# A change to a kernel

A Trainium2 kernel in Tile. Each change is traced through the code before it is run; then its result is given, and at the end why.

## The inputs

The reference program's inputs, by name, type and shape:

~~~text
x: float32 [8, 112, 512]
ctx_2048: float32 [8, 375, 512]
L0_attn_W_Q: float32 [16, 128, 512]
L0_attn_W_K: float32 [16, 128, 512]
L0_attn_W_V: float32 [16, 128, 512]
L0_attn_W_O: float32 [16, 512, 128]
L0_xattn_Wq: float32 [512, 512]
L0_xattn_Wg: float32 [512, 512]
L0_xattn_bg: float32 [512]
L0_xattn_Wkv: float32 [1024, 512]
L0_xattn_Wo: float32 [512, 512]
L0_ffn_router_weight: float32 [8, 512]
L0_ffn_router_bias: float32 [8]
L0_ffn_gate_up_proj: float32 [8, 512, 1024]
L0_ffn_gate_up_proj_bias: float32 [8, 1024]
L0_ffn_down_proj: float32 [8, 512, 512]
L0_ffn_down_proj_bias: float32 [8, 512]
~~~

## The kernel

This version passes the check below. Parts that the changes do not touch are left out, as marked.

~~~python
import itertools
import math
from contextlib import ExitStack
import concourse.bass as bass
import concourse.tile as tile
from concourse import mybir
from concourse._compat import with_exitstack
from concourse.masks import make_block_diagonal, make_identity
F32 = mybir.dt.float32
AF = mybir.ActivationFunctionType
I32 = mybir.dt.int32
U32 = mybir.dt.uint32
ALU = mybir.AluOpType
AX = mybir.AxisListType
ET = mybir.EngineType
ORDERED = {ET.PE, ET.DVE, ET.Activation, ET.SP}
P = 128
B, S, D = 8, 112, 512
T = B * S
NT = T // P
HALF = T // 2
C = D // P
NH, DH = 16, 128
G = 4
SC, NSC = 125, 3
XH = 32
E, I = 8, 512
W = 516
XF, XD, XS, XK = 512, 513, 514, 515
NB = T // P
NQ = 4
HB = P // 2
LISTS = ((5, slice(0, 3)), (6, slice(3, 5)), (NT, slice(13, 18)), (NT, slice(5, 13)))
EARLY, PAIRED, STEPS = 5, 13, 18
LATE = 5
LANES = [(s % NQ,) for s in range(EARLY)]
LANES += [((1, 2), (3, 0))[s % 2] for s in range(PAIRED - EARLY)]
LANES += [(1,), (2,), (3,), (0,), (1,)]
BIAS_AT = [0, 1, 2, 3, 0] + [1, 3] * 4 + [0, 2, 1, 3, 0]
LN_EPS = 1e-5
X_EPS = 1e-6
ALPHA, LIMIT = 1.702, 7.0
@with_exitstack
def decoder_layer(ctx: ExitStack, tc: tile.TileContext, t_in: dict, out: bass.AP):
    nc = tc.nc
    const = ctx.enter_context(tc.tile_pool(name="const", bufs=1))
    keep = ctx.enter_context(tc.tile_pool(name="keep", bufs=1))
    wts = ctx.enter_context(tc.tile_pool(name="wts", bufs=1))
    small = ctx.enter_context(tc.tile_pool(name="small", bufs=4))
    dram = ctx.enter_context(
        tc.tile_pool(name="dram", bufs=1, space=bass.MemoryType.DRAM)
    )
    psum = ctx.enter_context(
        tc.tile_pool(name="psum", bufs=4, space=bass.MemoryType.PSUM)
    )
    def bank(name: str, tag: str = "mm"):
        return psum.tile([P, 512], F32, tag=tag, name=name)
    slab = [wts.tile([P, C, 512], F32, name=f"slab{i}") for i in range(9)]
    def weights(which: str, i: int, at: int):
        w = slab[at]
        nc.sync.dma_start(out=w.rearrange("p c n -> p (c n)"), in_=t_in[which][i])
        return w
    xe = keep.tile([P, NT, W], F32, tag="xn", name="xn")
    xn = xe[:, :, :D]
    wv0 = slab[0]
    nc.scalar.dma_start(out=xn[:, 0, :], in_=t_in["x"][:P, :])
    for c in range(C):
        nc.sync.dma_start(out=wv0[:, c, :], in_=t_in["wv"][0][:, c * 512 : (c + 1) * 512])
    for t in range(1, NT):
        nc.sync.dma_start(out=xn[:, t, :], in_=t_in["x"][t * P : (t + 1) * P, :])
    ident = const.tile([P, P], F32, name="ident")
    make_identity(nc, ident)
    bdmask = const.tile([P, P], F32, name="bdmask")
    make_block_diagonal(nc, bdmask, XH)
    eps = const.tile([P, 1], F32, name="eps")
    nc.vector.memset(eps, LN_EPS)
    def counting(name: str, shape, pattern):
        c = const.tile(shape, F32, name=name)
        nc.gpsimd.iota(
            c,
            pattern=pattern,
            base=0,
            channel_multiplier=0,
            allow_small_or_imprecise_dtypes=True,
        )
        return c
    before = const.tile([P, P], F32, name="before")
    nc.gpsimd.memset(before, 1.0)
    nc.gpsimd.affine_select(
        out=before,
        in_=before,
# ... lines 92 to 97 left out
    allones = const.tile([P, P], F32, name="allones")
# ... lines 99 to 101 left out
    place = []
    for i, (_, at) in enumerate(LISTS[:-1]):
        n = at.stop - at.start
        place.append(counting(f"place{i}", [P, n, E], [[1, n], [0, E]]))
    pairs_ = const.tile([P, (PAIRED - EARLY) // 2, 2, E], F32, name="place_paired")
    for half in range(2):
        nc.gpsimd.iota(
            pairs_[half * HB : (half + 1) * HB],
            pattern=[[1, (PAIRED - EARLY) // 2], [PAIRED - EARLY, 2], [0, E]],
            base=half * (PAIRED - EARLY) // 2,
            channel_multiplier=0,
            allow_small_or_imprecise_dtypes=True,
        )
    place.append(pairs_.rearrange("p i q e -> p (i q) e"))
    nc.gpsimd.iota(
        xe[:, :, XK],
        pattern=[[P, NT]],
        base=0,
        channel_multiplier=1,
        allow_small_or_imprecise_dtypes=True,
    )
    upto = counting("upto", [P, NT + 1, E], [[0, NT + 1], [T, E]])
    store = dram.tile([(E * NB + 1) * P, W], F32, name="store")
    parts = dram.tile([2 * T + P, D], F32, name="parts")
# ... lines 126 to 135 left out
    flat = slab[7].rearrange("p c n -> p (c n)")
    gub, gubT = flat[:, : 16 * C], flat[: 16 * C, 512 : 512 + P]
    nc.scalar.dma_start(out=gub, in_=t_in["gub"])
    gubs = dram.tile([E, 2 * I], F32, name="gubs")
    def turn_biases():
        ps = bank("gubps", "aux")
        nc.tensor.transpose(ps[: 16 * C, :P], gub, ident)
        nc.scalar.copy(gubT, ps[: 16 * C, :P])
        nc.scalar.dma_start(
            out=gubs.rearrange("e (r p) -> (e r) p", p=P), in_=gubT
        )
    def clear(n: int):
        if n < E:
            part = store[n * T : (n + 1) * T, :].rearrange("(b p) w -> p b w", p=P)
            nc.sync.dma_start(
                out=part, in_=blank.unsqueeze(1).broadcast_to([P, NB, W])
            )
        else:
            nc.sync.dma_start(out=store[E * T :, :], in_=blank)
            nc.sync.dma_start(
                out=parts.rearrange("(n p) d -> p n d", p=P),
                in_=blank[:, :D].unsqueeze(1).broadcast_to([P, 2 * NT + 1, D]),
            )
# ... lines 159 to 171 left out
    closing = const.tile([P, 4, NT + LATE], F32, name="closing")
    def closing_stats(i: int, x):
        st = small.tile([P, 6], F32, tag="st", name=f"st_close_{i}")
        nc.vector.bn_stats(st, x)
        nc.vector.bn_aggr(closing[:, 0:2, i], st)
    def closing_roots(a: int, b: int):
        rstd = closing[:, 2, a:b]
        nc.scalar.activation(rstd, closing[:, 1, a:b], AF.Sqrt, bias=eps)
        nc.vector.reciprocal(rstd, rstd)
        nc.vector.scalar_tensor_tensor(
            closing[:, 3, a:b], closing[:, 0, a:b], -1.0, rstd, ALU.mult, ALU.mult
        )
    def closing_scale(i: int, x, by_act: bool):
        off, rstd = closing[:, 3, i : i + 1], closing[:, 2, i : i + 1]
        if by_act:
            nc.scalar.activation(x, x, AF.Identity, scale=rstd, bias=off)
        else:
            nc.vector.tensor_scalar(x, x, rstd, off, ALU.mult, ALU.add)
    def layernorm(t: int, name: str):
        st = small.tile([P, 6], F32, tag="st", name=f"st_{name}_{t}")
        nc.vector.bn_stats(st, xn[:, t, :])
        mv = small.tile([P, 2], F32, tag="mv", name=f"mv_{name}_{t}")
        nc.vector.bn_aggr(mv, st)
        sd = small.tile([P, 1], F32, tag="sd", name=f"sd_{name}_{t}")
        nc.scalar.activation(sd, mv[:, 1:2], AF.Sqrt, bias=eps)
        rstd = small.tile([P, 1], F32, tag="rstd", name=f"rstd_{name}_{t}")
        nc.vector.reciprocal(rstd, sd)
        nc.vector.tensor_scalar(
            xn[:, t, :], xn[:, t, :], mv[:, 0:1], rstd, ALU.subtract, ALU.mult
        )
    def feature_map(dst, ps, tmp):
        nc.vector.tensor_scalar_min(tmp, ps, 0.0)
        nc.scalar.activation(tmp, tmp, AF.Exp)
        nc.vector.scalar_tensor_tensor(dst, ps, 0.0, tmp, ALU.max, ALU.add)
    def project_and_add(aT, w, tag: str, tiles=range(NT), of="mm"):
        for t in tiles:
            ps = bank(f"{tag}_{t}", of)
            for c in range(C):
                nc.tensor.matmul(
                    ps,
                    aT[:, c, t * P : (t + 1) * P],
                    w[:, c, :],
                    start=(c == 0),
                    stop=(c == C - 1),
                )
            nc.vector.tensor_add(xn[:, t, :], xn[:, t, :], ps)
            yield t
    xT = keep.tile([P, C, T], F32, tag="xT", name="x0T")
    turned = transposing(xT, "x0T")
    with tc.tile_pool(name="att", bufs=2) as att:
        low, high = slice(0, C // 2), slice(C // 2, C)
        xs = keep.tile([P, 4, C // 2, HALF], F32, tag="big", name="xs", bufs=2)
        zT = keep.tile([P, G, T], F32, tag="big", name="zT", bufs=2)
# ... lines 225 to 227 left out
        v_buf = [att.tile([S, B, 512], F32, name=f"v{i}", bufs=1) for i in range(2)]
        def combine_tokens():
            b11, b12 = xT[:, low, :HALF], xT[:, low, HALF:]
            b21, b22 = xT[:, high, :HALF], xT[:, high, HALF:]
            nc.gpsimd.tensor_sub(xs[:, 2], b22, b12)
            nc.vector.tensor_sub(xs[:, 0], b12, b11)
            nc.vector.tensor_sub(xs[:, 1], b22, xs[:, 0])
            nc.vector.tensor_sub(xs[:, 3], b21, xs[:, 1])
        def combine_weights(out, w1, w2):
            nc.gpsimd.tensor_add(out[:, 0], w2[:, low], w2[:, high])
            nc.gpsimd.tensor_sub(out[:, 1], out[:, 0], w1[:, low])
            nc.gpsimd.tensor_sub(out[:, 2], w1[:, low], w2[:, low])
            nc.gpsimd.tensor_sub(out[:, 3], w1[:, high], out[:, 1])
# ... lines 241 to 245 left out
            def product(ps, a, b_, start: bool):
                for c in range(C // 2):
                    l, r = (b_, a) if turned_ else (a, b_)
                    nc.tensor.matmul(
                        ps[:rows, :n],
                        l[:, c, :],
                        r[:, c, :],
                        start=start and c == 0,
                        stop=c == C // 2 - 1,
                        skip_group_check=not start,
                    )
# ... lines 257 to 312 left out
        def project_qk(h: int, wq, wk, qk):
            hl = slice(h % G * DH, (h % G + 1) * DH)
            ws = att.tile([P, 4, C // 2, DH], F32, tag="ws", name=f"ws_{h}")
            combine_weights(ws, wq[:, :, hl], wk[:, :, hl])
            q, k = (att.tile([P, T], F32, tag=n, name=f"{n}_{h}") for n in "qk")
# ... lines 318 to 331 left out
        def patterns(h: int, qk):
            pats = []
            for half in range(2):
# ... lines 335 to 344 left out
                p = att.tile([S, 4, S], F32, tag="p", name=f"p_{h}_{half}", bufs=4)
# ... lines 346 to 360 left out
                nm = small.tile([S, 4], F32, tag="nm", name=f"nm_{h}_{half}")
# ... lines 362 to 364 left out
                rs = small.tile([S, 4], F32, tag="rs", name=f"rs_{h}_{half}")
# ... lines 366 to 370 left out
        def mix(h: int, pats):
            hl, v = h % G, v_buf[h // G % 2]
            for half, p in enumerate(pats):
# ... lines 374 to 378 left out
                pT = att.tile([S, HALF], F32, tag="pT", name=f"pT_{h}_{half}")
# ... lines 380 to 399 left out
        for h in range(NH + 1):
# ... lines 401 to 425 left out
            if h < NH:
                pats = patterns(h, qk)
            if h % G == 0 and h:
                if h == G:
                    ws = [slab[i].rearrange("p (a c) n -> p a c n", a=2) for i in (4, 5)]
                    nc.gpsimd.tensor_add(ws[0][:, 0], wv2[:, low], wv2[:, high])
                    nc.gpsimd.tensor_sub(ws[0][:, 1], ws[0][:, 0], wv1[:, low])
                    nc.vector.tensor_sub(ws[1][:, 0], wv1[:, low], wv2[:, low])
                    nc.vector.tensor_sub(ws[1][:, 1], wv1[:, high], ws[0][:, 1])
                    project_v_pair(1, wv1, wv2, [ws[0][:, 0], ws[0][:, 1], ws[1][:, 0], ws[1][:, 1]])
                elif h == 2 * G:
                    project_v(3, wv3)
                for t in project_and_add(zT, wo, f"ops_{h}"):
                    if h == NH:
                        layernorm(t, "ln1")
    rw = const.tile([P, C, E], F32, name="rw")
    nc.scalar.dma_start(out=rw.rearrange("p c e -> p (c e)"), in_=t_in["rw"])
    rb = const.tile([P, E], F32, name="rb")
    nc.scalar.dma_start(out=rb, in_=t_in["rb"].partition_broadcast(P))
    rows = const.tile([P, NT, 2], I32, name="rows")
    def route(t: int):
        x2T = side.tile([P, C, P], F32, tag="x2T", name=f"x2T_{t}")
        ps = bank(f"x2T_ps{t}", "aux")
# ... lines 449 to 459 left out
        def piece(name: str, n: int, dtype=F32):
            return small.tile([P, n], dtype, tag=name, name=f"{name}_{t}")
# ... lines 462 to 466 left out
        nc.vector.max_index(i8, m8, lg)
        i2 = piece("i2", 2)
        nc.vector.tensor_copy(i2, i8[:, :2])
        first, both = piece("first", E), piece("both", E)
        nc.vector.tensor_scalar(first, expert, i2[:, 0:1], None, ALU.is_equal)
        nc.vector.scalar_tensor_tensor(
            both, expert, i2[:, 1:2], first, ALU.is_equal, ALU.add
        )
        yield
        if t < LISTS[1][0] - 1:
            yield
        cps = bank(f"cps_{t}", "aux")
        nc.tensor.matmul(cps[:, :E], before, both, start=True, stop=True)
        nc.tensor.matmul(cps[:, E : 2 * E], allones, both, start=True, stop=True)
        at = piece("at", E)
        nc.vector.tensor_add(at, cps[:, :E], upto[:, t, :])
        nc.vector.tensor_add(upto[:, t + 1, :], cps[:, E : 2 * E], upto[:, t, :])
        where = piece("where", 2 * E)
        nc.vector.tensor_mul(where[:, :E], at, first)
        nc.vector.tensor_mul(where[:, E:], at, both)
        w2 = piece("w2", 2)
        nc.vector.tensor_reduce(
            w2, where.rearrange("p (k e) -> p k e", k=2), AX.X, ALU.add
        )
        nc.vector.tensor_copy(rows[:, t, 0:1], w2[:, 0:1])
# ... lines 492 to 501 left out
        for k in range(2):
            put = nc.gpsimd.indirect_dma_start(
                out=store,
                out_offset=bass.IndirectOffsetOnAxis(ap=rows[:, t, k : k + 1], axis=0),
                in_=xe[:, t, :],
                in_offset=None,
# ... lines 508 to 511 left out
    es = const.tile([P, STEPS], F32, name="es")
    eb = const.tile([P, 3, STEPS], I32, name="eb")
    taken = const.tile([P, len(LISTS) + 1, E + 1], F32, name="taken")
    nc.vector.memset(taken, 0.0)
    totals = {}
    def list_blocks(i: int):
        t, steps = LISTS[i]
        n = steps.stop - steps.start
        last = i == len(LISTS) - 1
        of_expert = 2 * NB if last else NB
        had = taken[:, i, :]
        def each(name: str):
            return const.tile([P, E], F32, name=f"{name}_{i}")
        def summed(out, e_last):
            nc.vector.tensor_reduce(out, e_last, AX.X, ALU.add)
            return out
        def per_step(e_row):
            return e_row.unsqueeze(1).broadcast_to([P, n, E])
        left, upto_e, jump = each("left"), each("upto_e"), each("jump")
        if not last:
            count = each("count")
            nc.vector.tensor_sub(count, upto[:, t, :], upto[:, 0, :])
            several = (False, True) if t == NT else (True,)
            for over_half in several:
                cmp = const.tile([P, E, NB], F32, name=f"cmp_{i}_{over_half}")
                if t == NT and over_half:
                    nc.vector.tensor_scalar_add(count, count, -float(HB))
                nc.vector.tensor_tensor(
                    cmp,
                    count.unsqueeze(2).broadcast_to([P, E, NB]),
                    blocks7,
                    ALU.is_gt if t == NT else ALU.is_ge,
                )
                totals[over_half] = summed(each(f"total{over_half}"), cmp if t == NT else cmp[:, :, 1:])
            nc.vector.tensor_sub(left, totals[True], had[:, :E])
        else:
# ... lines 548 to 550 left out
        nc.vector.tensor_tensor_scan(
            upto_e, allones[:, :E], left, 0.0, ALU.mult, ALU.add
        )
        past = const.tile([P, n, E], F32, name=f"past_{i}")
# ... lines 555 to 562 left out
        blk = const.tile([P, n], F32, name=f"blk_{i}")
# ... lines 564 to 569 left out
            def changed(now, then, half=None):
                on = slice(0, P) if half is None else slice(half * HB, (half + 1) * HB)
                a, b = es[on, now], es[on, then]
                nc.vector.tensor_tensor(
                    eb[on, 2, now], a, b.broadcast_to(a.shape), ALU.not_equal
                )
# ... lines 576 to 588 left out
    side = ctx.enter_context(tc.tile_pool(name="side", bufs=1))
    xblk = [side.tile([P, W], F32, name=f"xblk{i}") for i in range(NQ)]
    chains = []
    def tick():
        for chain in list(chains):
            if next(chain, "done") == "done":
                chains.remove(chain)
    def settle(n: int):
        while len(chains) > n:
            tick()
    with tc.tile_pool(name="cross", bufs=2) as cr:
# ... lines 600 to 607 left out
        bg = const.tile([P, C], F32, name="bg")
        nc.sync.dma_start(out=bg, in_=t_in["bg"])
        contexts = {}
        keys_of = [cr.tile([SC, NSC, 512], F32, name=f"kf{i}", bufs=1) for i in range(2)]
        values = [
            cr.tile([SC, NSC, NH, XH + 1], F32, name=f"values{i}", bufs=1) for i in range(2)
# ... lines 614 to 616 left out
        def load_context(b: int):
            cT = cr.tile([P, C, SC * NSC], F32, tag="cT", name=f"cT_{b}")
            nc.sync.dma_start(
                out=cT, in_=t_in["ctxT"][b].rearrange("(c p) s -> p c s", p=P)
            )
            contexts[b] = cT
# ... lines 623 to 630 left out
        def make_room(of_sums, of_ends):
            room["sums"] = [
                of_sums[:, i * 8 * SC : (i + 1) * 8 * SC].rearrange(
                    "p (a c n) -> p a c n", a=4, c=C // 2
                )
                for i in range(2)
            ]
            room["ends"] = [of_ends[:SC, i * 512 : (i + 1) * 512] for i in range(2)]
        def blocks_of(n: int):
            one, two = (contexts[b][:, :, sc * SC : (sc + 1) * SC] for b, sc in pairs[n])
            return one[:, low], two[:, low], one[:, high], two[:, high]
        def prepare_pair(n: int):
            if n < len(pairs):
                b11, b12, b21, b22 = blocks_of(n)
                t = room["sums"][n % 2]
                nc.gpsimd.tensor_sub(t[:, 0], b12, b11)
                nc.gpsimd.tensor_sub(t[:, 1], b22, t[:, 0])
                nc.gpsimd.tensor_sub(t[:, 2], b22, b12)
                nc.gpsimd.tensor_sub(t[:, 3], b21, t[:, 1])
        def project_pair(n: int):
# ... lines 651 to 654 left out
            def grouped(x):
                return x.rearrange("p (h e) -> p h e", h=NH)
            def product(ps, x, w, start: bool):
                for c in range(C // 2):
                    nc.tensor.matmul(
                        ps,
                        x[:, c, :],
                        w[:, c, :],
                        start=start and c == 0,
                        stop=c == C // 2 - 1,
                        skip_group_check=not start,
                    )
            def mapped(k, name: str):
                tmp = cr.tile([SC, 512], F32, tag="tmp", name=f"{name}_{n}")
                nc.vector.tensor_scalar_min(tmp, k, 0.0)
                nc.scalar.activation(tmp, tmp, AF.Exp)
                nc.vector.scalar_tensor_tensor(k, k, 0.0, tmp, ALU.max, ALU.add)
# ... lines 672 to 695 left out
        def summarize(b: int):
            kf, vs = keys_of[b % 2], values[b % 2]
            bdkv = cr.tile([P, C, P], F32, tag="bdkv", name=f"bdkv_{b}")
            bdks = cr.tile([P, C, P], F32, tag="bdks", name=f"bdks_{b}")
            ps = bank(f"sumps_{b}", "aux")
            sums = ps[:, : C * (XH + 1)].rearrange("p (g e) -> p g e", g=C)
            for g in range(C):
                for sc in range(NSC):
                    for j in range(C):
                        h = g * C + j
                        nc.tensor.matmul(
                            sums[j * XH : (j + 1) * XH, g, :],
                            kf[:, sc, h * XH : (h + 1) * XH],
                            vs[:, sc, h, :],
                            start=(sc == 0),
                            stop=(sc == NSC - 1),
                        )
            nc.vector.tensor_mul(
                bdks,
                bdmask.unsqueeze(1).broadcast_to([P, C, P]),
                sums[:, :, XH:].broadcast_to([P, C, P]),
            )
            nc.vector.tensor_mul(
                bdkv.rearrange("p g (j e) -> p g j e", j=C),
                bdmask.rearrange("p (j e) -> p j e", j=C)
                .unsqueeze(1)
                .broadcast_to([P, C, C, XH]),
                sums[:, :, :XH].unsqueeze(2).broadcast_to([P, C, C, XH]),
            )
            return bdkv, bdks
        def attend(b: int, bdkv, bdks, qf, gate):
            rows = slice(b * S, (b + 1) * S)
            dps = bank(f"dps_{b}", "aux")
            nps = bank(f"nps_{b}", "aux")
# ... lines 730 to 738 left out
            z = cr.tile([P, C, S], F32, tag="z", name=f"z_{b}")
# ... lines 740 to 756 left out
        xT = keep.tile([P, C, T], F32, tag="xT", name="x1T")
        for _ in transposing(xT, "x1T"):
            pass
        qf = keep.tile([P, C, T], F32, tag="big", name="qf", bufs=2)
        gate = keep.tile([P, C, T], F32, tag="big", name="gate", bufs=2)
        for n, w in (("xq", wxq), ("xg", wxg)):
            for g in range(C):
                for half in range(2):
                    cols = slice(half * HALF, (half + 1) * HALF)
                    ps = bank(f"{n}ps_{g}_{half}")
                    for c in range(C):
# ... lines 768 to 774 left out
                    if n == "xq":
                        tmp = cr.tile([P, HALF], F32, tag="tmp", name=f"qt_{g}_{half}")
                        feature_map(qf[:, g, cols], ps[:, :HALF], tmp)
                    else:
                        nc.scalar.activation(
                            gate[:, g, cols], ps[:, :HALF], AF.Sigmoid, bias=bg[:, g : g + 1]
                        )
        biases = keep.tile([P, NQ, 2 * I], F32, tag="xT", name="biases")
        free = biases.rearrange("p q n -> p (q n)")[:, 2 * I :]
        make_room(free, free[:, 16 * SC :])
        blocks = store.rearrange("(n p) w -> n p w", p=P)
        halves = store.rearrange("(n p) w -> n p w", p=HB)
        inside = "clamped where it is computed"
        def listed(what: int, s: int, half: int, engine, most: int):
            return nc.values_load(
                eb[half * HB : half * HB + 1, what, s : s + 1],
                engines=[engine],
                min_val=0,
                max_val=most,
                skip_runtime_bounds_check_because=inside,
            )
        def part_of(s: int, i: int):
            paired = len(LANES[s]) > 1
            if s >= PAIRED:
                return slice(0, P), LANES[s][0] in (0, 2)
            return (slice(i * HB, (i + 1) * HB) if paired else slice(0, P)), i
        experts_of = {}
        def fetch_inner(s: int, parts_=None):
            chosen = experts_of.setdefault(s, {})
            parts_ = range(len(LANES[s])) if parts_ is None else parts_
            for i in parts_:
                _, half = part_of(s, i)
                e = listed(0, s, half, ET.SP, E - 1)
                chosen[i] = e, listed(2, s, half, ET.SP, 1) if s >= EARLY else None
            for k, n in enumerate(("wg", "wu")):
                for i in parts_:
                    e, cond = chosen[i]
                    nc.sync.dma_start(
                        out=slab[3 * LANES[s][i] + k].rearrange("p c n -> p (c n)"),
                        in_=t_in[n][bass.ds(e, 1)].rearrange("o p n -> (o p) n"),
                        cond=cond,
                    )
            for i in parts_:
                on, _ = part_of(s, i)
                e, cond = chosen[i]
                if s >= PAIRED or (s < EARLY + 2 and i == 1):
                    cond = None
                nc.sync.dma_start(
                    out=biases[on, BIAS_AT[s], :],
                    in_=gubs[bass.ds(e, 1), :].broadcast_to([on.stop - on.start, 2 * I]),
                    cond=cond,
                )
        def fetch_down(s: int, parts_=None):
            for i in range(len(LANES[s])) if parts_ is None else parts_:
                e, cond = experts_of[s][i]
                nc.sync.dma_start(
                    out=slab[3 * LANES[s][i] + 2].rearrange("p c n -> p (c n)"),
                    in_=t_in["wd"][bass.ds(e, 1)].rearrange("o p n -> (o p) n"),
                    cond=cond,
                )
        downs = {}
        def fetch_down_bias(s: int):
            downs[s] = side.tile([P, D], F32, tag="down_bias", name=f"down_bias_{s}", bufs=2)
            for i, (e, _) in experts_of.pop(s).items():
                on, _ = part_of(s, i)
                nc.sync.dma_start(
                    out=downs[s][on],
                    in_=t_in["db"][bass.ds(e, 1), :].broadcast_to([on.stop - on.start, D]),
                )
        def fetch_tokens(s: int):
            xb = xblk[s % len(xblk)]
            paired = len(LANES[s]) > 1
            for i in range(len(LANES[s])):
                n = listed(1, s, i, ET.Pool, E * NB * (2 if paired else 1))
                if paired:
                    to, of = xb[i * HB : (i + 1) * HB], halves
                else:
                    to, of = xb, blocks
                nc.gpsimd.dma_start(
                    out=to, in_=of[bass.ds(n, 1)].rearrange("o p w -> (o p) w")
                )
            return xb
        def close(t: int):
            for _ in project_and_add(gate, wxo, "xops", (t,), "aux"):
                layernorm(t, "ln2")
            yield
            if t < LISTS[1][0] - 1:
                yield
            yield from route(t)
            if t == LISTS[0][0] - 1:
                list_blocks(0)
                fetch_inner(0)
                fetch_down(0)
                fetch_down_bias(0)
                ahead_x.extend(fetch_tokens(s) for s in range(3))
            elif t == LISTS[1][0] - 1:
                list_blocks(1)
                ahead_x.append(fetch_tokens(3))
            elif t == NT - 1:
                list_blocks(2)
                list_blocks(3)
        nums = const.tile([P, STEPS], I32, name="nums")
        keys = const.tile([P, STEPS], F32, name="keys")
        others = const.tile([P, LATE], I32, name="others")
        def transposed_block(name: str, src, pool, tag: str):
            ps = bank(f"{name}_ps", "aux")
            for c in range(C):
                nc.tensor.transpose(
                    ps[:, c * P : (c + 1) * P], src[:, c * P : (c + 1) * P], ident
                )
            out = pool.tile([P, C, P], F32, tag=tag, name=name)
            nc.scalar.copy(out.rearrange("p c n -> p (c n)"), ps)
            return out
        def start(s: int, *home):
            xb = ahead_x.pop(0)
            st = {"x": xb, "bias": biases[:, BIAS_AT[s], :]}
            st["bT"] = transposed_block(f"bT_{s}", xb, *home)
            nc.vector.tensor_copy(keys[:, s : s + 1], xb[:, XK : XK + 1])
            st["first"] = small.tile([P, 1], F32, tag="is_first", name=f"is_first_{s}")
            nc.vector.tensor_tensor(
                st["first"], xb[:, XF : XF + 1], es[:, s : s + 1], ALU.is_equal
            )
            st["score"] = small.tile([P, 1], F32, tag="score", name=f"score_{s}")
            nc.vector.scalar_tensor_tensor(
                st["score"],
                xb[:, XD : XD + 1],
                st["first"],
                xb[:, XS : XS + 1],
                ALU.mult,
                ALU.add,
            )
            st["num"] = nums[:, s : s + 1]
            nc.vector.scalar_tensor_tensor(
                st["num"], st["first"], float(T), xb[:, XK : XK + 1], ALU.mult, ALU.add
            )
            st["late"] = s - (STEPS - LATE)
            if st["late"] >= 0:
                at = small.tile([P, 1], F32, tag="other_at", name=f"other_at_{s}")
                nc.vector.scalar_tensor_tensor(
                    at, st["first"], -float(T), xb[:, XK : XK + 1], ALU.mult, ALU.add
                )
                st["other"] = others[:, st["late"] : st["late"] + 1]
                nc.vector.tensor_scalar(
                    st["other"], at, float(T), float(2 * T), ALU.add, ALU.min
                )
            return st
        prepare_pair(2)
        ahead_x = []
        in_order = ctx.enter_context(tc.manual_schedule(engines=ORDERED))
        for b in range(B):
            if b + 1 < B:
                ns = (3 * b // 2 + 2,) if b % 2 == 0 else (3 * (b + 1) // 2, 3 * (b + 1) // 2 + 1)
                work = itertools.chain.from_iterable(
                    itertools.chain(project_pair(n), (None,)) for n in ns
                )
            else:
                work = iter(())
                steps = [start(0, side, "bT")]
                fetch_inner(1)
                fetch_down(1)
                fetch_down_bias(1)
                fetch_inner(2)
            next(work, None)
            tick()
            sums = summarize(b)
            tick()
            if next(work, 0) is None:
                tick()
            attend(b, *sums, qf, gate)
            tick()
            if next(work, 0) is None:
                tick()
            if 0 < b < B - 1:
                chains.append(close(b - 1))
                tick()
            for _ in work:
# ... lines 951 to 953 left out
    with tc.tile_pool(name="moe", bufs=2, reuse_waits="tile") as moe:
        for tag in ("bT", "aT"):
            for i in range(2):
                moe.tile([P, C, P], F32, tag=tag, name=f"{tag}_{-1 - i}")
        slab.extend(
            moe.tile([P, C, 512], F32, name=f"slab{i}", bufs=1) for i in range(9, 12)
        )
        sums = keep.tile([P, C, T], F32, tag="big", name="sums", bufs=2)
        sums = sums.rearrange("p c n -> p (c n)")
        seconds = keep.tile([P, NT, D], F32, tag="big", name="seconds", bufs=2)
        def parts_of(s: int):
            n = P // len(LANES[s])
            return [(slice(i * n, (i + 1) * n), q) for i, q in enumerate(LANES[s])]
        def project(s: int, st, k: int):
            ps = bank(f"gups_{s}_{k}")
            for c in range(C):
                for rows_, q in parts_of(s):
                    nc.tensor.matmul(
                        ps[rows_],
                        st["bT"][:, c, rows_],
                        slab[3 * q + k][:, c, :],
                        start=(c == 0),
                        stop=(c == C - 1),
                    )
            a = moe.tile([P, I], F32, tag=f"gu{k}", name=f"gu_{s}_{k}")
            nc.vector.tensor_add(a, ps, st["bias"][:, k * I : (k + 1) * I])
            if k == 0:
                nc.vector.tensor_scalar_min(a, a, LIMIT)
                sg = moe.tile([P, I], F32, tag="sg", name=f"sg_{s}")
                nc.scalar.activation(sg, a, AF.Sigmoid, scale=ALPHA)
                st["g"], st["sg"] = a, sg
            else:
                nc.vector.tensor_scalar(a, a, LIMIT, -LIMIT, ALU.min, ALU.max)
                nc.vector.scalar_tensor_tensor(
                    st["g"], st["g"], st["score"], st["sg"], ALU.mult, ALU.mult
                )
                nc.vector.scalar_tensor_tensor(
                    st["g"], a, 1.0, st["g"], ALU.add, ALU.mult
                )
        def down(s: int, st):
            ps = bank(f"yps_{s}", "aux")
            for c in range(C):
                for rows_, q in parts_of(s):
                    nc.tensor.matmul(
                        ps[rows_],
                        st["aT"][:, c, rows_],
                        slab[3 * q + 2][:, c, :],
                        start=(c == 0),
                        stop=(c == C - 1 and s < STEPS - 1),
                    )
            if s == STEPS - 1:
                finish(ps, st)
                return
            y = moe.tile([P, D], F32, tag="y", name=f"y_{s}")
            nc.vector.scalar_tensor_tensor(
                y, downs.pop(s), st["score"], ps, ALU.mult, ALU.add
            )
            add_token(y, st)
            st["y"] = y
            if s < STEPS - 2:
                nc.gpsimd.indirect_dma_start(
                    out=parts,
                    out_offset=bass.IndirectOffsetOnAxis(ap=st["num"], axis=0),
                    in_=y,
                    in_offset=None,
                )
            if s == STEPS - LATE - 1:
                for t in range(NT):
                    for k, to in ((1, xn), (0, seconds)):
                        nc.sync.dma_start(
                            out=to[:, t, :],
                            in_=parts[k * T + t * P : k * T + (t + 1) * P, :],
                        )
            if STEPS - LATE - 1 <= s < STEPS - 2:
                gather(steps[s + 1])
            if s == STEPS - 3:
                gather(steps[s + 2])
        def add_token(y, st):
            nc.vector.scalar_tensor_tensor(
                y, st["x"][:, :D], st["first"], y, ALU.mult, ALU.add
            )
        def gather(st):
            st["sum"] = sums[:, st["late"] * D : (st["late"] + 1) * D]
            nc.gpsimd.indirect_dma_start(
                out=st["sum"],
                out_offset=None,
                in_=parts,
                in_offset=bass.IndirectOffsetOnAxis(ap=st["other"], axis=0),
            )
        def write(st):
            i = st["late"]
            put = nc.gpsimd.indirect_dma_start(
                out=out,
                out_offset=bass.IndirectOffsetOnAxis(ap=places[:, i : i + 1], axis=0),
                in_=st["sum"],
                in_offset=None,
                bounds_check=T - 1,
                oob_is_err=False,
            )
            if i:
                tc.declare_no_dep(put.ins, group="late", reason="rows differ")
            tc.add_to_no_dep_group("late", put.ins)
        def close_tiles():
            for t in range(NT):
                nc.vector.tensor_add(xn[:, t, :], xn[:, t, :], seconds[:, t, :])
                closing_stats(t, xn[:, t, :])
                if t % 2:
                    yield
            closing_stats(NT, steps[STEPS - LATE]["sum"])
            yield
            closing_roots(0, NT + 1)
            yield
            for t in range(NT):
                closing_scale(t, xn[:, t, :], t % 2 == 0)
                nc.sync.dma_start(out=out[t * P : (t + 1) * P, :], in_=xn[:, t, :])
                if t % 3 == 2:
                    yield
            closing_scale(NT, steps[STEPS - LATE]["sum"], False)
        def close_steps(*several):
            late = [(NT + s - (STEPS - LATE), steps[s]) for s in several]
            for i, st in late:
                closing_stats(i, st["sum"])
            closing_roots(late[0][0], late[-1][0] + 1)
            for i, st in late:
                closing_scale(i, st["sum"], False)
        again = small.tile([P, LATE], F32, tag="again", name="again", bufs=1)
        nc.vector.memset(again, 0.0)
        places = small.tile([P, LATE], I32, tag="places", name="places", bufs=1)
        diag = sums[:, LATE * D + 4 * P : LATE * D + 5 * P]
        def find_again(j: int):
            a = STEPS - LATE
            n = j - a
            ps = bank(f"keys_{j}", "aux")
            nc.tensor.matmul(ps[:, :P], allones, diag, start=True, stop=True)
            same = sums[:, LATE * D : LATE * D + n * P].rearrange("p (i k) -> p i k", i=n)
            nc.vector.tensor_tensor(
                same,
                ps[:, :P].unsqueeze(1).broadcast_to([P, n, P]),
                keys[:, a:j].unsqueeze(2).broadcast_to([P, n, P]),
                ALU.is_equal,
            )
            twice = small.tile([P, LATE], F32, tag="twice", name=f"twice_{j}")
            nc.vector.tensor_reduce(twice[:, :n], same, AX.X, ALU.add)
            nc.vector.tensor_add(again[:, :n], again[:, :n], twice[:, :n])
            if j == STEPS - 1:
                nc.vector.scalar_tensor_tensor(
                    places, again, float(T + P), keys[:, a:], ALU.mult, ALU.add
                )
                steps[j]["same"] = same[:, n - 1, :]
        def finish(ps, st):
            before_ = steps[STEPS - 2]
            nc.tensor.matmul(ps, st["same"], before_["y"], start=False, stop=True)
            nc.vector.tensor_add(st["sum"], st["sum"], ps)
            close_steps(STEPS - 1)
        def fetch_next(s: int, fetch):
            todo = {}
            for q in LANES[s]:
                n = next((n for n in range(s + 1, STEPS) if q in LANES[n]), None)
                if n is not None:
                    todo.setdefault(n, []).append(LANES[n].index(q))
            for n in sorted(todo):
                fetch(n, sorted(todo[n]))
        for s in range(STEPS + 1):
            st = steps[s] if s < STEPS else None
            before_ = steps[s - 1] if s else None
            if st:
                project(s, st, 0)
                if s == 0:
                    settle(0)
                    chains.append(close(NT - 1))
                tick()
            if s - 2 >= STEPS - LATE:
                before_last = steps[s - 2]
                nc.vector.tensor_add(before_last["sum"], before_last["sum"], before_last["y"])
            if s == STEPS - LATE + 2:
                chains.append(close_tiles())
            if before_:
                before_["aT"] = transposed_block(f"aT_{s - 1}", before_["g"], moe, "aT")
            if s == STEPS:
                close_steps(STEPS - 2)
            if s + 1 < STEPS:
                steps.append(start(s + 1, moe, "bT"))
                if s + 1 > STEPS - LATE:
                    nc.vector.tensor_scalar_mul(diag, ident, keys[:, s + 1 : s + 2])
                if s > STEPS - LATE + 1:
                    tick()
                if s == 2:
                    settle(0)
            if st:
                project(s, st, 1)
                tick()
                if s == 0:
                    fetch_down(2)
                    fetch_inner(3)
                    fetch_down(3)
                if s not in (1, PAIRED):
                    fetch_next(s, fetch_inner)
                if s == 2:
                    fetch_next(1, fetch_inner)
            if STEPS - LATE <= s < STEPS - 1:
                find_again(s + 1)
            if s == STEPS - 2:
                settle(0)
                write(steps[STEPS - LATE])
            if s == STEPS - 1:
                close_steps(STEPS - 4, STEPS - 3)
                nc.vector.scalar_tensor_tensor(
                    st["sum"], downs[s], st["score"], st["sum"], ALU.mult, ALU.add
                )
                add_token(st["sum"], st)
            if before_:
                down(s - 1, before_)
                tick()
                if s == PAIRED:
                    fetch_next(s, fetch_inner)
                fetch_next(s - 1, fetch_down)
                if s + 1 < STEPS:
                    fetch_down_bias(s + 1)
                if s + 3 < STEPS:
                    ahead_x.append(fetch_tokens(s + 3))
            if s == STEPS - 1:
                write(steps[STEPS - 4])
                write(steps[STEPS - 3])
            if s == STEPS:
                write(steps[STEPS - 2])
                write(steps[STEPS - 1])
def _blocks(a):
    n = a.shape[0]
    return a.reshape(n, C, P, 512).transpose(0, 2, 1, 3).reshape(n, P, C * 512)
def _laid_out(i):
    def columns(a):
        return a.reshape(D, -1, 512).transpose(1, 0, 2)
    w_q, w_k, w_v = (
        i[f"L0_attn_W_{n}"].reshape(NH * DH, D).transpose(1, 0) for n in "QKV"
    )
    gu, gub = i["L0_ffn_gate_up_proj"], i["L0_ffn_gate_up_proj_bias"]
    return {
        "x": i["x"].reshape(T, D),
        "ctxT": i["ctx_2048"].transpose(0, 2, 1),
# ... lines 1193 to 1202 left out
        "rb": i["L0_ffn_router_bias"],
        "wg": _blocks(gu[:, :, 0::2]),
        "wu": _blocks(gu[:, :, 1::2]),
        "gub": gub.reshape(E, C, P, 2).transpose(2, 0, 3, 1).reshape(P, E * 2 * C),
        "wd": _blocks(i["L0_ffn_down_proj"]),
        "db": i["L0_ffn_down_proj_bias"],
    }
def kernel(**inputs):
# ... lines 1211 to 1215 left out
    for name, a in _laid_out({k: _np.asarray(v) for k, v in inputs.items()}).items():
        a = _np.ascontiguousarray(a)
        arrays[f"in_{name}_dram"] = a
        args[name] = nc.dram_tensor(
            f"in_{name}_dram", a.shape, mybir.dt.from_np(a.dtype), kind="ExternalInput"
        ).ap()
    out = nc.dram_tensor("out_dram", (T, D), F32, kind="ExternalOutput").ap()
    with tile.TileContext(nc) as tc:
        decoder_layer(tc, args, out)
    r = _run(nc, [arrays], core_ids=[0])
    return r.results[0]["out_dram"].reshape(B, S, D)
~~~

## The check

Each version is built for the chip and then run in the instruction-level simulator with its race detector on. The run must end, and the outputs must be finite and agree with the reference within bounds. A version can fail by a data race, a semaphore race, a deadlock, NaN or inf, wrong values, a read of memory that it has not written, or a refusal by the build. The simulator fills memory that was never written with NaN and refuses most reads of bytes that still belong to an earlier tile. Tile gives a tile its slot at its first write; tiles of one tag take their slots in the order in which the code first writes them, while other ready work may be reordered; a deadlock over slots is found when the kernel is built.

## Change 1, to the kernel above

~~~diff
--- before.py
+++ after.py
@@ -30,13 +30,18 @@
 NB = T // P
 NQ = 4
 HB = P // 2
-LISTS = ((5, slice(0, 3)), (6, slice(3, 5)), (NT, slice(13, 18)), (NT, slice(5, 13)))
+LISTS = (
+    (4, slice(0, 1)),
+    (5, slice(1, 3)),
+    (6, slice(3, 5)),
+    (NT, slice(13, 18)),
+    (NT, slice(5, 13)),
+)
 EARLY, PAIRED, STEPS = 5, 13, 18
 LATE = 5
 LANES = [(s % NQ,) for s in range(EARLY)]
 LANES += [((1, 2), (3, 0))[s % 2] for s in range(PAIRED - EARLY)]
 LANES += [(1,), (2,), (3,), (0,), (1,)]
-BIAS_AT = [0, 1, 2, 3, 0] + [1, 3] * 4 + [0, 2, 1, 3, 0]
 LN_EPS = 1e-5
 X_EPS = 1e-6
 ALPHA, LIMIT = 1.702, 7.0
@@ -473,7 +478,7 @@
             both, expert, i2[:, 1:2], first, ALU.is_equal, ALU.add
         )
         yield
-        if t < LISTS[1][0] - 1:
+        if t < LISTS[2][0] - 1:
             yield
         cps = bank(f"cps_{t}", "aux")
         nc.tensor.matmul(cps[:, :E], before, both, start=True, stop=True)
@@ -782,6 +787,8 @@
         biases = keep.tile([P, NQ, 2 * I], F32, tag="xT", name="biases")
         free = biases.rearrange("p q n -> p (q n)")[:, 2 * I :]
         make_room(free, free[:, 16 * SC :])
+        nc.gpsimd.memset(biases[:, 0, :], 0.0)
+        nc.gpsimd.memset(free[:, 16 * SC :], 0.0)
         blocks = store.rearrange("(n p) w -> n p w", p=P)
         halves = store.rearrange("(n p) w -> n p w", p=HB)
         inside = "clamped where it is computed"
@@ -799,14 +806,17 @@
                 return slice(0, P), LANES[s][0] in (0, 2)
             return (slice(i * HB, (i + 1) * HB) if paired else slice(0, P)), i
         experts_of = {}
-        def fetch_inner(s: int, parts_=None):
+        def fetch_inner(s: int, parts_=None, of=(0, 1)):
             chosen = experts_of.setdefault(s, {})
             parts_ = range(len(LANES[s])) if parts_ is None else parts_
             for i in parts_:
+                if i in chosen:
+                    continue
                 _, half = part_of(s, i)
                 e = listed(0, s, half, ET.SP, E - 1)
                 chosen[i] = e, listed(2, s, half, ET.SP, 1) if s >= EARLY else None
-            for k, n in enumerate(("wg", "wu")):
+            for k in of:
+                n = ("wg", "wu")[k]
                 for i in parts_:
                     e, cond = chosen[i]
                     nc.sync.dma_start(
@@ -814,16 +824,6 @@
                         in_=t_in[n][bass.ds(e, 1)].rearrange("o p n -> (o p) n"),
                         cond=cond,
                     )
-            for i in parts_:
-                on, _ = part_of(s, i)
-                e, cond = chosen[i]
-                if s >= PAIRED or (s < EARLY + 2 and i == 1):
-                    cond = None
-                nc.sync.dma_start(
-                    out=biases[on, BIAS_AT[s], :],
-                    in_=gubs[bass.ds(e, 1), :].broadcast_to([on.stop - on.start, 2 * I]),
-                    cond=cond,
-                )
         def fetch_down(s: int, parts_=None):
             for i in range(len(LANES[s])) if parts_ is None else parts_:
                 e, cond = experts_of[s][i]
@@ -832,15 +832,23 @@
                     in_=t_in["wd"][bass.ds(e, 1)].rearrange("o p n -> (o p) n"),
                     cond=cond,
                 )
-        downs = {}
-        def fetch_down_bias(s: int):
-            downs[s] = side.tile([P, D], F32, tag="down_bias", name=f"down_bias_{s}", bufs=2)
-            for i, (e, _) in experts_of.pop(s).items():
-                on, _ = part_of(s, i)
-                nc.sync.dma_start(
-                    out=downs[s][on],
-                    in_=t_in["db"][bass.ds(e, 1), :].broadcast_to([on.stop - on.start, D]),
-                )
+        flat = biases.rearrange("p q n -> p (q n)")
+        def inner_bias(s: int):
+            return flat[:, s % 2 * 2 * I : (s % 2 + 1) * 2 * I]
+        def down_bias(s: int):
+            at = 4 * I + s % 4 * D
+            return flat[:, at : at + D]
+        def fetch_biases(s: int):
+            for to, of in ((inner_bias(s), gubs), (down_bias(s), t_in["db"])):
+                for i, (e, _) in experts_of[s].items():
+                    on, _ = part_of(s, i)
+                    to_ = to[on.start : on.stop : XH]
+                    nc.sync.dma_start(
+                        out=to_, in_=of[bass.ds(e, 1), :].broadcast_to(to_.shape)
+                    )
+        def spread_biases(s: int):
+            for b in (inner_bias(s), down_bias(s)):
+                nc.vector.stream_shuffle(b, b, [0] * XH)
         def fetch_tokens(s: int):
             xb = xblk[s % len(xblk)]
             paired = len(LANES[s]) > 1
@@ -858,21 +866,21 @@
             for _ in project_and_add(gate, wxo, "xops", (t,), "aux"):
                 layernorm(t, "ln2")
             yield
-            if t < LISTS[1][0] - 1:
+            if t < LISTS[2][0] - 1:
                 yield
             yield from route(t)
-            if t == LISTS[0][0] - 1:
-                list_blocks(0)
-                fetch_inner(0)
-                fetch_down(0)
-                fetch_down_bias(0)
-                ahead_x.extend(fetch_tokens(s) for s in range(3))
-            elif t == LISTS[1][0] - 1:
-                list_blocks(1)
-                ahead_x.append(fetch_tokens(3))
-            elif t == NT - 1:
-                list_blocks(2)
-                list_blocks(3)
+            for i, (n, steps_) in enumerate(LISTS):
+                if t == n - 1:
+                    list_blocks(i)
+                    if i == 0:
+                        fetch_inner(0)
+                        fetch_down(0)
+                    if i == 1:
+                        fetch_inner(1, of=(0,))
+                    if i < 3:
+                        ahead_x.extend(
+                            fetch_tokens(s) for s in range(steps_.start, min(steps_.stop, NQ))
+                        )
         nums = const.tile([P, STEPS], I32, name="nums")
         keys = const.tile([P, STEPS], F32, name="keys")
         others = const.tile([P, LATE], I32, name="others")
@@ -887,7 +895,7 @@
             return out
         def start(s: int, *home):
             xb = ahead_x.pop(0)
-            st = {"x": xb, "bias": biases[:, BIAS_AT[s], :]}
+            st = {"x": xb, "bias": inner_bias(s)}
             st["bT"] = transposed_block(f"bT_{s}", xb, *home)
             nc.vector.tensor_copy(keys[:, s : s + 1], xb[:, XK : XK + 1])
             st["first"] = small.tile([P, 1], F32, tag="is_first", name=f"is_first_{s}")
@@ -930,9 +938,9 @@
             else:
                 work = iter(())
                 steps = [start(0, side, "bT")]
-                fetch_inner(1)
+                fetch_inner(1, of=(1,))
+                fetch_biases(0)
                 fetch_down(1)
-                fetch_down_bias(1)
                 fetch_inner(2)
             next(work, None)
             tick()
@@ -1006,7 +1014,7 @@
                 return
             y = moe.tile([P, D], F32, tag="y", name=f"y_{s}")
             nc.vector.scalar_tensor_tensor(
-                y, downs.pop(s), st["score"], ps, ALU.mult, ALU.add
+                y, down_bias(s), st["score"], ps, ALU.mult, ALU.add
             )
             add_token(y, st)
             st["y"] = y
@@ -1116,6 +1124,10 @@
         for s in range(STEPS + 1):
             st = steps[s] if s < STEPS else None
             before_ = steps[s - 1] if s else None
+            if s == 0:
+                spread_biases(0)
+            if s + 1 < STEPS:
+                fetch_biases(s + 1)
             if st:
                 project(s, st, 0)
                 if s == 0:
@@ -1125,8 +1137,6 @@
             if s - 2 >= STEPS - LATE:
                 before_last = steps[s - 2]
                 nc.vector.tensor_add(before_last["sum"], before_last["sum"], before_last["y"])
-            if s == STEPS - LATE + 2:
-                chains.append(close_tiles())
             if before_:
                 before_["aT"] = transposed_block(f"aT_{s - 1}", before_["g"], moe, "aT")
             if s == STEPS:
@@ -1141,6 +1151,8 @@
                     settle(0)
             if st:
                 project(s, st, 1)
+                if s == STEPS - LATE + 2:
+                    chains.append(close_tiles())
                 tick()
                 if s == 0:
                     fetch_down(2)
@@ -1158,7 +1170,7 @@
             if s == STEPS - 1:
                 close_steps(STEPS - 4, STEPS - 3)
                 nc.vector.scalar_tensor_tensor(
-                    st["sum"], downs[s], st["score"], st["sum"], ALU.mult, ALU.add
+                    st["sum"], down_bias(s), st["score"], st["sum"], ALU.mult, ALU.add
                 )
                 add_token(st["sum"], st)
             if before_:
@@ -1167,10 +1179,10 @@
                 if s == PAIRED:
                     fetch_next(s, fetch_inner)
                 fetch_next(s - 1, fetch_down)
-                if s + 1 < STEPS:
-                    fetch_down_bias(s + 1)
                 if s + 3 < STEPS:
                     ahead_x.append(fetch_tokens(s + 3))
+            if s + 1 < STEPS:
+                spread_biases(s + 1)
             if s == STEPS - 1:
                 write(steps[STEPS - 4])
                 write(steps[STEPS - 3])
~~~

### Trace

1. Hunks in order.
- `LISTS` gains an entry, now (4, 0:1), (5, 1:3), (6, 3:5), (NT, 13:18), (NT, 5:13). `BIAS_AT` goes.
- The `route` and `close` thresholds become `LISTS[2][0] - 1`.
- Two Pool memsets go into `biases` (tag xT).
- `fetch_inner` gains `of`, keeps earlier loaded values, and loses its bias DMA.
- `fetch_down_bias` and its `side` tile go. `inner_bias`, `down_bias`, `fetch_biases` and `spread_biases` come, all inside `biases`.
- `close` loops over `LISTS`. Its step-1 gate weights (slab 3) move into close(4).
- At b = 7: `fetch_inner(1, of=(1,))` and `fetch_biases(0)`.
- `down` and the last step read `down_bias(s)`.
- The main loop fetches biases at its start and spreads them at its end. `close_tiles` is appended later in s = 15.

2. Lists. `LISTS[2][0]` is 6, which is what `LISTS[1][0]` was, so both thresholds stay at 5. Does list 0 have one full block after 4 tiles? Those give 512 tokens, 1024 assignments over 8 experts; with at most 127 each the sum is 1016, so one block exists. After 5 tiles: 1280 - 1016 = 264, more than two blocks' worth, so three. After 6: 1536 - 1016 = 520, so five. Steps 0, 1-2 and 3-4 are therefore covered. `place` builds four entries from `LISTS[:-1]` and the paired one lands at index 4, which matches the last list. `taken` has `len(LISTS) + 1` rows. The printed part of `list_blocks` goes by `last` and `t == NT`; its lines 548-550, 555-562, 564-569 and 576-588 are left out.

3. Token order. close(3) appends fetch 0; close(4) appends range(1, 3); close(5) appends range(3, min(5, 4)), that is 3; i = 3 and 4 append nothing. `ahead_x.pop(0)` therefore gets 0, 1, 2, 3, then `s + 3` from s = 1. At t = 6 the loop calls `list_blocks(3)` then `list_blocks(4)`, the old order of the two NT lists.

4. Early weights. Does `fetch_inner(0)` at the end of close(3), or slab 3 at the end of close(4), overwrite a weight that a later `project_pair` still reads? Slabs 0, 1, 2 and 3 are written. The placement of the cross weights that `project_pair` reads is on lines 600-607, which are left out. Old code already wrote slabs 0-2 after close(4). Slab 3 moves from b = 7 to close(4), while slab 4 stays at b = 7. This remains open on unseen lines.

5. Bytes of `biases`: 4096 floats per partition. `inner_bias` takes 0:1024 and 1024:2048; `down_bias` takes 2048 + (s % 4)·512, ending at 4096. `make_room` puts the sums at 1024:3024 (2 × 1000) and the ends at 3024:4048 on partitions 0:125. Does a shuffle read an unwritten byte, since the DMA fills only partitions 0, 32, 64, 96? Columns 0:1024 are cleared by `memset(biases[:, 0, :], 0.0)`. 1024:2024 and 2024:3024 are filled on all 128 partitions by `prepare_pair(2)` and the odd pair 3. 3024:4096 is cleared by `memset(free[:, 16 * SC :], 0.0)`, which also covers partitions 125-127 and columns 4048:4096. No hole remains.

6. Is the room still in use when biases arrive? Pair 11 is projected in b = 6 (`3 * 6 // 2 + 2`); b = 7 has `work = iter(())`. `fetch_biases(0)` comes after that in program order and writes 0:1024 and 2048:2560. Tile orders the DMA behind the earlier PE and Pool accesses of the same tile.

7. Does `fetch_biases(s + 1)` always find every lane in `experts_of[s + 1]`?
- s = 0, 1: steps 1 and 2 were chosen by b = 7.
- s = 2, 3: steps 3 and 4 were chosen at s = 0 (`fetch_inner(3)`; `fetch_next(0)` gives lane 0's next step, 4).
- s = 4: step 5 has lanes 1 and 2, both fetched at s = 2.
- s = 5: step 6 has lane 3 from s = 3 and lane 0 from s = 4.
- s = 6: step 7 from s = 5; the pattern goes on to step 12 from s = 10.
- s = 12, 13: steps 13 and 14 from s = 11. s = 14, 15: steps 15 and 16 from s = 12. s = 16: step 17 from the delayed fetch at s = 13.

All are complete. Dropping the `pop` leaves the entries for the later `fetch_down`. The last use of each value moves little, and `chosen` is not reloaded.

8. Shapes. A paired step has `on` = 0:64 or 64:128, hence partitions 0, 32 or 64, 96; a single step has four rows. The source is `[1, N]` broadcast to `[2, N]` or `[4, N]`; a repeated DMA source is allowed. The step of 32 partitions lies in dim 0, the dim from which a DMA takes partitions. Half boundaries coincide with 32-partition quadrants, so `[0] * XH` spreads each row over its own quadrant and the two experts do not mix.

9. Is the shuffle legal in fp32 and in place? The Trainium skill, on the Vector engine, lists `STREAM_SHUFFLE` for fp32 SBUF at 1× only. The 2-port modes split a tensor in two; a 1× shuffle does not, and source and destination are the same addresses. Reads of partition 0 and writes of it carry the same value. The operands start at partition 0, a single quadrant.

10. Reuse. At iteration s the DMA writes inner half (s + 1) % 2, last read by project(s - 1, ·, 1) one iteration earlier. Down slot (s + 1) % 4 was last read by down(s - 3) in iteration s - 2. At s = 17 `down_bias(17)` is slot 1 and was spread at the end of s = 16. Step 0 is spread before project(0). Every reader follows its `spread_biases` in the DVE's order, and Tile puts waits between DMA, shuffle and read.

11. Deadlock. SP takes `fetch_biases(s + 1)` ahead of that iteration's weights. It waits on the previous iteration's DVE reads; the shuffle at the end of iteration s waits on that DMA. All these waits point backwards in program order, so no cycle forms. Tag xT's first write is now a memset, still after the last read of `x1T`.

12. `close_tiles` in s = 15: its sum for step 13 is added at `s - 2 >= STEPS - LATE`, before the append. `settle(0)` at s = 16 finishes it before `write(steps[13])`. The order on `out` holds.

13. Names: the rebinding of `flat` comes after `gub` and `gubT` are already views, and `turn_biases` uses only those. No printed `downs`, `BIAS_AT` or `fetch_down_bias` survives.

14. Weighing: no printed line gives a fault. The riskiest new access is the in-place shuffle over partitions that the DMA did not write, closed by the two memsets and `prepare_pair`. What remains is the early slab-3 load and the unseen part of `list_blocks`. The forecast is a pass.

Verdict before the run: it passes the check (chance of passing: 76 in 100).

### Result

The version passed the check. It also gave the right result on a Trainium2 chip.

## Why change 1 passed

A near version read memory that it had not written, or went out of bounds:

~~~text
RuntimeError: Attempt to read data for sbuf tensor biases_2419 (id: 272) accessed memory that's potentially conflicting with
  - x1T_2254 (line 762, id: 261)
~~~

From that version to this one:

~~~diff
--- before.py
+++ after.py
@@ -788,4 +788,6 @@
         free = biases.rearrange("p q n -> p (q n)")[:, 2 * I :]
         make_room(free, free[:, 16 * SC :])
+        nc.gpsimd.memset(biases[:, 0, :], 0.0)
+        nc.gpsimd.memset(free[:, 16 * SC :], 0.0)
         blocks = store.rearrange("(n p) w -> n p w", p=P)
         halves = store.rearrange("(n p) w -> n p w", p=HB)
@@ -805,12 +807,15 @@
             return (slice(i * HB, (i + 1) * HB) if paired else slice(0, P)), i
         experts_of = {}
-        def fetch_inner(s: int, parts_=None):
+        def fetch_inner(s: int, parts_=None, of=(0, 1)):
             chosen = experts_of.setdefault(s, {})
             parts_ = range(len(LANES[s])) if parts_ is None else parts_
             for i in parts_:
+                if i in chosen:
+                    continue
                 _, half = part_of(s, i)
                 e = listed(0, s, half, ET.SP, E - 1)
                 chosen[i] = e, listed(2, s, half, ET.SP, 1) if s >= EARLY else None
-            for k, n in enumerate(("wg", "wu")):
+            for k in of:
+                n = ("wg", "wu")[k]
                 for i in parts_:
                     e, cond = chosen[i]
@@ -872,5 +877,5 @@
                         fetch_down(0)
                     if i == 1:
-                        fetch_inner(1)
+                        fetch_inner(1, of=(0,))
                     if i < 3:
                         ahead_x.extend(
@@ -934,4 +939,5 @@
                 work = iter(())
                 steps = [start(0, side, "bT")]
+                fetch_inner(1, of=(1,))
                 fetch_biases(0)
                 fetch_down(1)
@@ -1132,6 +1138,4 @@
                 before_last = steps[s - 2]
                 nc.vector.tensor_add(before_last["sum"], before_last["sum"], before_last["y"])
-            if s == STEPS - LATE + 2:
-                chains.append(close_tiles())
             if before_:
                 before_["aT"] = transposed_block(f"aT_{s - 1}", before_["g"], moe, "aT")
@@ -1148,4 +1152,6 @@
             if st:
                 project(s, st, 1)
+                if s == STEPS - LATE + 2:
+                    chains.append(close_tiles())
                 tick()
                 if s == 0:
~~~

`spread_biases` shuffles whole `[P, ...]` slices in place, so it reads all 128 partitions. `fetch_biases` writes only `to[on.start : on.stop : XH]`, the partitions 0, 32, 64 and 96. The other partitions must have been written earlier under the name `biases`.

That tile takes tag `xT`, the tag of `x1T`. Before the biases the tile serves as the room that `make_room` lays out: sums in columns 1024:3024, written by `prepare_pair`, and ends in 3024:4048 on partitions 0:125 only, whose writer is on left-out lines. Columns 0:1024, columns 4048:4096 and partitions 125-127 of 3024:4096 lie outside the room and had no printed writer.

`nc.gpsimd.memset(biases[:, 0, :], 0.0)` and `nc.gpsimd.memset(free[:, 16 * SC :], 0.0)` fill them. The near version lacks both, and its message reports a read of `biases_2419` that may still hold `x1T_2254`. The message names no instruction; likely it is the shuffle of `inner_bias(0)` in columns 0:1024, the first such read.

The rule comes from the message and the stated check: most reads may not take bytes of an earlier tile until the new tile writes them. The values read there are discarded, since mask `[0] * XH` copies row 0 of each 32. The kernel before the change filled every partition by a broadcast DMA, so it needed no clearing. The near version on a chip: not run.

The trace in hindsight. The forecast was right. Step 5 decided it: it asked whether the shuffle reads a byte that the DMA leaves unwritten and closed this with the two memsets. Its bounds recount correctly: 1024:2024, 2024:3024, ends to 4048, slice to 4096. Step 5 rested partly on left-out lines: of the calls that fill the sums only `prepare_pair(2)` is printed, and the call for an odd pair is not. Steps 2 and 4 left the hidden parts of `list_blocks` and the last use of the early-written slabs open; the pass settles both for this check, as it does the strided DMA of step 8 and the in-place shuffle of step 9.

To carry over. When a full broadcast into a reused slot is replaced by a few rows and an in-place shuffle over all partitions, list the writers of every column and partition that the shuffle reads, including those whose values it discards.
